# A change to a kernel

A Trainium2 kernel in raw Bass. Each change is traced through the code before it is run; then its result is given, and at the end why.

## The inputs

From the reference program:

~~~python
kernel_name = 'mk_gnn_resnorm_d2_gnn_r32_97d25c'
~~~

The reference program's inputs, by name, type and shape:

~~~text
x: float32 [3125, 256]
src: int32 [50000]
dst: int32 [50000]
edge_weight: float32 [50000]
L0_gnn_W: float32 [512, 256]
L0_gnn_b: float32 [256]
L1_gnn_Wl0: float32 [256, 256]
L1_gnn_Wr0: float32 [256, 256]
L1_gnn_att0: float32 [8, 32]
L1_gnn_b0: float32 [256]
L1_gnn_Wl1: float32 [256, 256]
L1_gnn_Wr1: float32 [256, 256]
L1_gnn_att1: float32 [8, 32]
L1_gnn_b1: float32 [256]
~~~

## The kernel

This version passes the check below. Parts that the changes do not touch are left out, as marked.

~~~python
import concourse.bass as bass
from concourse import mybir
from contextlib import ExitStack
FP32 = mybir.dt.float32
BF16 = mybir.dt.bfloat16
I32 = mybir.dt.int32
ALU = mybir.AluOpType
ACT = mybir.ActivationFunctionType
AX = mybir.AxisListType.X
P = 128
N, D, H, E = 3125, 256, 8, 50000
C = D // H
NT = -(-N // P)
# ... lines 14 to 16 left out
EB = NB + 1
EP = EB * P
G = 4
PAIRS = (NB + 2 * NT - 1) // 2
NI = -(-2 * PAIRS // G) * G
NG = NI // G
IR = NI // G
K = P // H
WG = K // G
NW = -(-NI // K)
RING = 3 * WG
LAG = 2 * WG - 2
LINE = H * (K + 1) + P
NJ = NT - 1
VS = EB // G + NJ
# ... lines 32 to 37 stand in the diff
SKIP = 60000.0
PIECES = 5
# ... lines 40 to 43 left out
    def __init__(self, eng, sem, base=0):
        self.eng, self.sem, self.n = eng, sem, base
# ... lines 46 to 49 left out
def build(nc, x, src, dst, edge_weight, W0, b0, gat, out):
    top = ExitStack()
    def sb(name, shape, dt):
        return top.enter_context(nc.sbuf_tensor(name, shape, dt))
    def dram(name, shape, dt):
        return nc.dram_tensor(name, shape, dt)
    def group_of(value, most):
        return nc.s_assert_within(value, 0, most, skip_runtime_bounds_check_because="visit v is at tile j(v) <= v, and groups + tiles - 1 visits leave v - j(v) < groups")
    def locals_of(q):
        return loc_d[G * q:G * q + G, :].rearrange("g q -> (g q)").rearrange("(a n) -> a n", a=1).broadcast_to([P, G * P])
    def piece(k):
        return slice(k * (NT // PIECES), (k + 1) * (NT // PIECES))
# ... lines 62 to 67 stand in the diff
        k = stage_no[0]
        ctx = ExitStack()
# ... lines 70 to 74 left out
        def sem(name):
            sems.append(nc.alloc_semaphore(name=f"s{k}_{name}"))
            return sems[-1]
        ps = lambda name, shape: ctx.enter_context(nc.psum_tensor(f"p{k}_{name}", shape, FP32))
        return ctx, sem, ps
    with top:
        src_d = dram("src_sorted", [EB, P], FP32)
        dst_d = dram("dst_sorted", [EB, P], FP32)
        prev_d = dram("prev_dst", [EB, P], FP32)
        next_d = dram("next_dst", [EB, P], FP32)
        pos_d = dram("position", [EB, P], FP32)
# ... lines 86 to 91 stand in the diff
        iota_row = sb("iota_row", [P, P], FP32)
        iota_p = sb("iota_p", [P, 1], FP32)
        minus_p = sb("minus_p", [P, 1], FP32)
        ident = sb("ident", [P, P], FP32)
        ones = sb("ones", [P, P], FP32)
        step_no = sb("step_no", [P, G], FP32)
        tile_no = sb("tile_no", [P, NT], FP32)
        X = sb("X", [P, NT * D], FP32)
# ... lines 100 to 108 stand in the diff
        NLOC = sb("NLOC", [P, NI], FP32)
        END = sb("END", [P, NI], FP32)
        SRCI = sb("SRCI", [P, NI], I32)
        JROW = sb("JROW", [1, P], I32)
        JP = sb("JP", [1, NI // 2], I32)
        FIRST = sb("FIRST", [P, P], FP32)
# ... lines 115 to 121 stand in the diff
        WB = sb("WB", [P, 4 * D], FP32)
        VEC = sb("VEC", [P, 3, D], FP32)
        STATS = sb("STATS", [P, NT, 8], FP32)
        MOM = sb("MOM", [P, NT, 2], FP32)
        RSTD = sb("RSTD", [P, NT, 2], FP32)
        x1_d = dram("x1", [NP, D], FP32)
# ... lines 128 to 131 left out
        ctx, sem, ps = stage()
        with ctx:
# ... lines 134 to 171 left out
            rows = [part[:, NT * EB + k * G * P:NT * EB + (k + 1) * G * P].rearrange("p (g q) -> p g q", g=G)[0:IR]
# ... lines 173 to 182 left out
            consts, chain = sem("consts"), sem("chain")
# ... lines 184 to 197 left out
            with nc.Block() as block:
                @block.sync
                def _(sp):
# ... lines 201 to 212 left out
                    sp.dma_start(sup_d[E:E + P, :], gath[:, 0:UW]).then_inc(zeros_stored, 16)
                    sp.dma_start(sup_d[E + P:EP, :], gath[0:EP - E - P, 0:UW]).then_inc(zeros_stored, 16)
# ... lines 215 to 233 left out
                    for q in range(4):
                        sp.dma_start(LBC[:, q, :], locals_of(q)).then_inc(first_in, 16)
# ... lines 236 to 273 left out
                def _(dve):
# ... lines 275 to 335 left out
                    dve.tensor_tensor(RT, ends, CD[:, 0:NT], ALU.subtract).then_inc(ranks_ready, 1)
# ... lines 337 to 376 left out
                def _(act):
                    act.wait_ge(pad_set, 2)
                    load_edges(act, SIi, src, src_in)
                    for k, col in enumerate((NLOC[:, :], None, WGT, RESET, END[:, :])):
                        if col is not None:
                            act.wait_ge(trans, k + 1)
                            act.activation(col, psum_tr[k % 4][:, 0:NI], ACT.Copy).then_inc(evac_act, 1)
                @block.tensor
                def _(pe):
# ... lines 386 to 390 left out
                    pe.matmul(psum_bnd[:, NJ:2 * NJ], ones[:, :], CD[:, NT:NT + NJ], start=True, stop=True).then_inc(bounds_ready, 1)
# ... lines 392 to 395 left out
                    pe.matmul(psum_bnd[:, 0:NJ], ones[:, :], CD[:, 1:1 + NJ], start=True, stop=True).then_inc(offsets_ready, 1)
# ... lines 397 to 411 left out
        ctx, sem, ps = stage()
        with ctx:
            U = gath[:, 0:4 * G * UW].rearrange("p (s g w) -> p s g w", s=4, g=G)
            expd = [ps(f"expd{k}", [P, 2, 512]) for k in range(2)]
            loc_in = [sem(f"loc_in{k}") for k in range(4)]
# ... lines 417 to 431 left out
            XT0 = OH[:, 0, 0:2, :].rearrange("p k q -> p (k q)")
            Wl, Wr, att = gat[0][0:3]
            def linear_at(q):
                t, left = divmod(q - 34, 3)
# ... lines 436 to 447 stand in the diff
                            sp.dma_start(VEC[:, 0, :], b0.rearrange("(a n) -> a n", a=1).broadcast_to([P, D])).then_inc(weights_in, 16)
# ... lines 449 to 451 left out
                        if q == 40:
                            sp.wait_ge(edge_ready, 1)
# ... lines 454 to 460 stand in the diff
                    def resets():
                        dve.memset(RST[:, :, P:P + 1], 0.0)
                        dve.memset(NO_EDGE[:, 0:D], 0.0)
                        dve.memset(NO_EDGE[:, D:XW], -BIG).then_inc(edge_ready, 1)
# ... lines 465 to 472 left out
                    def lines():
                        link(dve.memset(LINES, -BIG))
                        dve.wait_ge(turned, 1)
                        link(dve.tensor_copy(NEAR, low[0:NW, P:P + 1]))
                        dve.tensor_copy(LINES[:, 0:H * (K + 1)].rearrange("p (h k) -> p h k", h=H)[:, :, 1:K + 1],
                                        low[0:NW, 0:P].rearrange("p (h k) -> p h k", h=H))
                        dve.tensor_scalar(LINES[:, H * (K + 1):], iota_row[0:NW, :], NEAR, 0.0, ALU.add, ALU.is_equal).then_inc(lines_ready, 1)
                    def own_weights():
                        WT = OH[:, 1].rearrange("p (k d) q -> p k (d q)", k=2)
# ... lines 482 to 487 left out
                    def scale(q):
# ... lines 489 to 493 left out
                    for q in range(NG):
# ... lines 495 to 498 left out
                        if q == 32:
                            lines()
                        if q >= 4:
                            dve.wait_ge(loc_in[q % 4], 16 * (q // 4))
# ... lines 503 to 508 stand in the diff
                        if q:
                            scale(q - 1)
# ... lines 511 to 518 left out
                def _(pe):
# ... lines 520 to 527 left out
                    for q in range(NG):
                        if 10 <= q < 10 + BANKS:
                            turn_rows(q - 10)
                        if q == 28:
                            pe.wait_ge(lows_ready, 1)
                            pe.transpose(low[0:NW, 0:P], LOWC, ident[:, :])
                            pe.transpose(low[0:NW, P:P + 1], NLOC[0:1, ::K], ident[0:1, 0:1]).then_inc(turned, 1)
                        tiles = tiles_of(pe, 2 * q, 2)
# ... lines 536 to 564 left out
                def _(act):
                    for q in range(NG):
# ... lines 567 to 570 left out
                        for g in range(2):
                            i = G * q + g
# ... lines 573 to 578 stand in the diff
                            if t:
                                act.wait_ge(x_prod, t)
                            act.activation(XT0, low[:, 0:D], ACT.Copy).then_inc(x_flat, 1)
                        if 10 <= q < 10 + BANKS:
                            b = q - 10
# ... lines 584 to 589 stand in the diff
                        pool.wait_ge(u_ready, q + 1)
                        pool.wait_ge(second_half, q + 1)
# ... lines 592 to 597 left out
                    for s in range(4):
                        pool.wait_ge(scattered[s], 64 * len(range(s, NG, 4)))
        ctx, sem, ps = stage()
        with ctx:
# ... lines 602 to 605 left out
            cleared, loc_ready, hot_ready, sum_ready, added = (sem("cleared"), sem("loc_ready"), sem("hot_ready"),
                                                               sem("sum_ready"), sem("added"))
            turns = VS // 4
            sup_rows = sup_d[:, :].rearrange("(m g p) w -> m p g w", g=G, p=P)
            with nc.Block() as block:
# ... lines 611 to 619 left out
                def _(sp):
                    def one(v, s, turn, past):
# ... lines 622 to 625 left out
                        sp.dma_start(U[:, s], sup_rows[bass.ds(m, 1)].rearrange("a p g w -> (a p) g w")).then_inc(rows_in[s], 16)
# ... lines 627 to 631 left out
                def _(dve):
                    def hots(v, s, turn, past):
# ... lines 634 to 636 left out
                        dve.tensor_tensor(LS[:, s % 2, :], U[:, s, :, D], FIRST[:, bass.ds(v, 1)].broadcast_to([P, G]), ALU.subtract).then_inc(loc_ready, 1)
                        dve.wait_ge(loc_ready, v + 1)
                        dve.tensor_tensor(OH[:, s % 2], iota_row[:, :].unsqueeze(1).broadcast_to([P, G, P]),
                                          LS[:, s % 2, :].unsqueeze(2).broadcast_to([P, G, P]), ALU.is_equal).then_inc(hot_ready, 1)
                    def add(v, s, past):
                        j = dve.value_load(JROW[0:1, bass.ds(v, 1)], min_val=0, max_val=NJ)
                        dve.wait_ge(sum_ready, v + 1)
                        if past:
                            dve.wait_ge(added, v)
                        dve.tensor_tensor(SUP[:, bass.ds(j, 1), :], SUP[:, bass.ds(j, 1), :], sums[s][:, 0:D].unsqueeze(1), ALU.add).then_inc(added, 1)
# ... lines 647 to 656 left out
                def _(pe):
                    def one(v, s, turn, past):
                        pe.wait_ge(hot_ready, v + 1)
                        if past == 4:
                            pe.wait_ge(added, v - 3)
                        for g in range(G):
                            ins = pe.matmul(sums[s][:, 0:D], OH[:, s % 2, g, :], U[:, s, g, 0:D], start=(g == 0), stop=(g == G - 1))
# ... lines 664 to 669 stand in the diff
            psum_h, psum_o, psum_l = [[ps(f"{n}{k}", [P, 512]) for k in range(2)] for n in "hol"]
            BORDER = (0, 4, 8, 12, 16, 20, 25)
            PARTS = len(BORDER) - 1
            LEAD = BORDER[2]
            DEEP = 6
# ... lines 675 to 678 left out
            LR = gath[:, 0:2 * DEEP * XW].rearrange("p (s k w) -> p s k w", s=DEEP, k=2)
            XTX = gath[:, 2 * DEEP * XW:2 * DEEP * XW + 2 * D].rearrange("p (s w) -> p s w", s=2)
            FREE = 4 * G * UW + NT * D
            ZR = gath[:, FREE:FREE + DEEP * XW].rearrange("p (s h c) -> p s h c", s=DEEP, h=H)
            XTS = gath[:, FREE + DEEP * XW:FREE + DEEP * XW + 2 * D].rearrange("p (s w) -> p s w", s=2)
            O = work[:, 0:2 * D].rearrange("p (s d) -> p s d", s=2)
            turned_s, turned_x, flat_s, flat_x, prod_h, prod_o = (
# ... lines 686 to 694 stand in the diff
                return a.rearrange("p (h c) -> p h c", c=C)
            with nc.Block() as block:
                @block.sync
                def _(sp):
                    done = 0
                    for t in range(NT):
# ... lines 701 to 704 left out
                        sp.wait_ge(lin_copied, t + 1)
                        sp.dma_start(tab_d[P * t:P * t + P, :], LR[:, t % DEEP, 0, 0:XW]).then_inc(rows_stored[t % DEEP], 16)
# ... lines 707 to 710 left out
                def _(pool):
                    CLEAR = {18: slice(0, 9), 20: slice(9, 17), 22: slice(17, NT)}
                    for t in range(NT):
                        pool.wait_ge(rows_copied, t + 1)
                        if t >= DEEP:
# ... lines 716 to 722 stand in the diff
                @block.scalar
                def _(act):
                    def evacuate(kind, t):
# ... lines 726 to 729 left out
                        act.activation(dst[:, t % 2, :], src[:, 0:D], ACT.Copy).then_inc(flat, 1)
                    def rows(t):
# ... lines 732 to 738 stand in the diff
                            act.wait_ge(self_ready, t - DEEP + 1)
                        act.activation(ZR[:, t % DEEP, :, C], psum_l[t % 2][:, 0:H], ACT.Copy)
                        act.activation(LR[:, t % DEEP, 0, D:XW], psum_l[t % 2][:, 0:H], ACT.Copy).then_inc(lin_copied, 1)
# ... lines 742 to 752 left out
                def _(pe):
# ... lines 754 to 769 left out
                    for i, (kind, t) in enumerate(order):
# ... lines 771 to 780 left out
                        else:
                            if t >= 2:
                                pe.wait_ge(lin_copied, t - 1)
# ... lines 784 to 791 left out
                def _(dve):
# ... lines 793 to 812 left out
                    def own(t):
                        dve.wait_ge(weighted, t + 1)
                        dve.wait_ge(lin_copied, t + 1)
                        dve.tensor_reduce(OWN[:, t, :], ZR[:, t % DEEP], AX, ALU.add).then_inc(self_ready, 1)
                    def tile(t):
                        Zt = ZR[:, t % DEEP, :, 0:C]
                        dve.wait_ge(z_ready, t + 1)
                        dve.scalar_tensor_tensor(Zt, Zt, 0.0, heads(VEC[:, 2, :]), ALU.max, ALU.mult).then_inc(weighted, 1)
# ... lines 821 to 827 left out
                        if kind == "o" and t >= 2:
                            tile(t - 2)
# ... lines 830 to 836 stand in the diff
                expd = [ps(f"expd{k}", [P, 2, 512]) for k in range(2)]
                sums = [ps(f"sums{k}", [P, 512]) for k in range(2)]
# ... lines 839 to 841 left out
                rows = turned[:, P:]
# ... lines 843 to 858 left out
                BOTH = line[0:1, 0:2 * (NEXT + 2)].rearrange("p (b w) -> p b w", b=2)[:, :, 0:KX].rearrange("p b (h k) -> p b h k", h=H)[:, :, :, 0:K]
                ENDS = line[0:1, 2 * NEXT + 4:2 * NEXT + 4 + 2 * P]
# ... lines 861 to 878 stand in the diff
                        return range(t - LAG, t - LAG + 1) if t >= LAG else range(0)
                    return range(min(NG, late + 2 * (t - NG)), min(NG, late + 2 * (t - NG) + 2))
                STEPS = NG + LAG // 2 + 1
                def groups(u):
                    return min(WG, NG - WG * u)
# ... lines 884 to 891 left out
                def slots(q, g0, g1):
                    i = G * (q % RING)
                    return ROWS[:, i + g0:i + g1, :]
                def weigh(eng, q, g0, g1, by):
                    R = slots(q, g0, g1)[:, :, 0:D].rearrange("p g (h c) -> p g h c", h=H)
                    return eng.tensor_tensor(R, R, by.unsqueeze(3).broadcast_to([P, g1 - g0, H, C]), ALU.mult)
                with nc.Block() as block:
                    @block.sync
                    def _(sp):
                        def lines(u):
# ... lines 902 to 907 stand in the diff
                                Wl, Wr, att = gat[layer + 1][0:3]
# ... lines 909 to 912 left out
                        for q in range(NG):
                            if q == NG // 2:
                                ahead(sp)
# ... lines 916 to 923 stand in the diff
                        sp.wait_ge(next_in, 64 if layer < len(gat) - 1 else 16)
                        sp.wait_ge(rows_back, 16)
                    @block.gpsimd
                    def _(pool):
                        def gather(q):
                            if q >= RING:
                                pool.wait_ge(summed, 2 * (q - RING + 1))
                            pool.nop(nofuse=True)
                            for g in range(G):
# ... lines 933 to 945 stand in the diff
                            tiles = tiles_of(pe, 2 * q, 2)
                            pe.wait_ge(gathered[q % RING], 64 * (q // RING + 1))
                            if q >= 2:
                                pe.wait_ge(weighted, q - 1)
# ... lines 950 to 959 stand in the diff
                        for t in range(STEPS):
                            if t + 1 < NG:
# ... lines 962 to 970 left out
                                pe.transpose(FINAL, BWD[:, 0:P], ident[:, :]).then_inc(final, 1)
# ... lines 972 to 978 stand in the diff
                                        pe.wait_ge(added, 2 * a - 1 + k)
                                    for g in (2 * k, 2 * k + 1):
                                        ins = pe.matmul(sums[k][:, 0:RW], OH[:, a % 2, g, :], slots(a, g, g + 1)[:, 0, :], start=(g % 2 == 0), stop=(g % 2 == 1))
                                    ins.then_inc(summed, 1)
# ... lines 983 to 988 left out
                            if u is not None:
                                pe.wait_ge(scored, WG * u + groups(u))
# ... lines 991 to 994 left out
                    def _(dve):
# ... lines 996 to 1000 left out
                        dve.memset(line[:, :], -BIG).then_inc(set_up, 1)
                        def product(q):
                            if q == WG * (NW - 1):
                                dve.memset(SC[:, (NW - 1) % 2, :, G * groups(NW - 1):], -BIG)
                            dve.wait_ge(expanded, q + 1)
# ... lines 1006 to 1010 left out
                            ins.then_inc(weighted, 1)
                        def score(q):
                            k = G * (q % WG)
                            dve.wait_ge(weighted, q + 1)
                            dve.wait_ge(lin_ready, q + 1)
                            dve.tensor_reduce(SC[:, q // WG % 2, :, k:k + G].rearrange("p h k -> p k h"), Tv[:, q % 2], AX, ALU.add).then_inc(scored, 1)
# ... lines 1017 to 1040 left out
                        def shift(u):
# ... lines 1042 to 1044 left out
                            if u:
                                dve.wait_ge(exps, 2 * u)
                            dve.tensor_tensor(SHIFTED[:, 0:n, :], SC[:, u % 2, :, 0:n].rearrange("p h k -> p k h"), TOP, ALU.subtract).then_inc(shifted, 1)
                            dve.tensor_tensor(at_chunk(u, n)[:, :, XW:RW], TOP, END[:, K * u:K * u + n].unsqueeze(2).broadcast_to([P, n, H]),
                                              ALU.mult).then_inc(shifted, 1)
                        def add_sum(a, k, tiles):
                            j = tiles[2 * (a % WG) + k]
                            dve.wait_ge(summed, 2 * a + k + 1)
                            if a or k:
                                dve.wait_ge(added, 2 * a + k)
                            dve.tensor_tensor(ACC[:, bass.ds(j, 1), :], ACC[:, bass.ds(j, 1), :], sums[k][:, 0:RW].unsqueeze(1), ALU.add).then_inc(added, 1)
                        def grow(u, tile):
                            R = ACC[:, bass.ds(tile, 1), 0:D].rearrange("p a (h c) -> p (a h) c", h=H)
                            S = ACC[:, bass.ds(tile, 1), D:XW].rearrange("p a h -> p (a h)")
                            dve.wait_ge(grown, u + 1)
                            dve.wait_ge(added, 2 * WG * u)
# ... lines 1061 to 1069 stand in the diff
                            link(dve.tensor_tensor(WT, WB[:, :].rearrange("p (k n) -> p k n", k=2)[:, :, 0:D],
                                                   VEC[:, 1, :].unsqueeze(1).broadcast_to([P, 2, D]), ALU.mult))
                            dve.tensor_reduce(WA, WT.rearrange("p k (h c) -> p k h c", c=C), AX, ALU.add)
                        tiles = fresh = None
                        for t in range(STEPS):
                            batch = sums_at(t)
# ... lines 1076 to 1089 left out
                            for a in batch:
# ... lines 1091 to 1093 left out
                                dve.wait_ge(exps, 2 * (a // WG) + (2 if last else 1))
                                weigh(dve, a, 2, G, slots(a, 2, G)[:, :, D:XW] if last else EXPS[:, G * (a % WG) + 2:G * (a % WG) + G, :]).then_inc(by_dve, 1)
# ... lines 1096 to 1101 left out
                                if a % WG == 0:
                                    tiles = fresh
# ... lines 1104 to 1110 left out
                            if layer < len(gat) - 1 and t == NG + 1:
                                next_weights()
# ... lines 1113 to 1141 stand in the diff
                        def exponent(u):
                            n = G * groups(u)
                            act.wait_ge(shifted, 2 * u + 2)
                            if u < NW - 1:
                                act.activation(EXPS[:, 0:n, :], SHIFTED[:, 0:n, :], ACT.Exp).then_inc(exps, 1)
                            act.activation(at_chunk(u, n)[:, :, D:XW], SHIFTED[:, 0:n, :], ACT.Exp).then_inc(exps, 1 if u < NW - 1 else 2)
                        def rise(u):
# ... lines 1149 to 1151 left out
                            act.activation(CR[:, 2:2 + H], CR[:, 2:2 + H], ACT.Relu).then_inc(risen, 1)
                        def factor(u):
                            act.wait_ge(risen, u + 1)
# ... lines 1155 to 1190 stand in the diff
                                factor(u)
                                exponent(u)
            ctx, sem, ps = stage()
            with ctx:
                SW = work[:, 0:NT * H].rearrange("p (t h) -> p t h", h=H)
# ... lines 1196 to 1200 left out
                top_ready, exps_ready, chain, shares_ready, own_ready, gelu_in, gelu_ready = (
                    sem("top_ready"), sem("exps_ready"), sem("chain"), sem("shares_ready"), sem("own_ready"), sem("gelu_in"), sem("gelu_ready"))
# ... lines 1203 to 1211 left out
                def shares(dve, link):
# ... lines 1213 to 1216 left out
                    dve.tensor_tensor(SW, OWN[:, :, :], DN, ALU.subtract).then_inc(top_ready, 1)
# ... lines 1218 to 1242 left out
                def gelu(act, k):
                    act.wait_ge(gelu_in, k + 1)
                    act.activation(XL[:, span(k)], XL[:, span(k)], ACT.Gelu).then_inc(gelu_ready, 1)
                if layer < len(gat) - 1:
# ... lines 1247 to 1255 stand in the diff
                    rows_stored = [sem(f"rows_stored{k}") for k in range(DEEP)]
                    def part(at, n):
                        return gath[:, 12 * D + at:12 * D + at + n]
                    LR = part(0, 2 * DEEP * XW).rearrange("p (s k w) -> p s k w", s=DEEP, k=2)
                    ZR = part(2 * DEEP * XW, DEEP * XW).rearrange("p (s h c) -> p s h c", s=DEEP, h=H)
                    def heads(a):
                        return a.rearrange("p (h c) -> p h c", c=C)
                    with nc.Block() as block:
                        @block.sync
                        def _(sp):
                            for t in range(NT):
                                sp.wait_ge(lin_copied, t + 1)
                                sp.dma_start(tab_d[P * t:P * t + P, :], LR[:, t % DEEP, 0, 0:XW]).then_inc(rows_stored[t % DEEP], 16)
# ... lines 1269 to 1271 left out
                        def _(pool):
                            own_parts(pool)
                            for t in range(NT):
                                pool.wait_ge(rows_copied, t + 1)
                                if t >= DEEP:
# ... lines 1277 to 1283 stand in the diff
                                    pool.memset(ACC[:, span(k)], 0.0)
                        @block.scalar
                        def _(act):
                            exponents(act)
                            def evacuate(t):
                                act.wait_ge(transposed, t + 1)
                                if t >= 2:
                                    act.wait_ge(product, t - 1)
                                act.activation(XT[:, t % 2, 0:D], psum_t[t % 2][:, 0:D], ACT.Copy).then_inc(evacuated, 1)
                            gelu(act, 0)
                            evacuate(0)
                            for t in range(NT):
                                if t + 1 < NT:
                                    evacuate(t + 1)
# ... lines 1298 to 1304 stand in the diff
                                    act.wait_ge(self_ready, t - DEEP + 1)
                                act.activation(ZR[:, t % DEEP, :, C], psum_l[t % 2][:, 0:H], ACT.Copy)
                                act.activation(LR[:, t % DEEP, 0, D:XW], psum_l[t % 2][:, 0:H], ACT.Copy).then_inc(lin_copied, 1)
# ... lines 1308 to 1310 left out
                        def _(pe):
                            def transpose(t):
                                if t in BORDER:
                                    pe.wait_ge(x_ready, BORDER.index(t) + 1)
                                if t >= 2:
                                    pe.wait_ge(evacuated, t - 1)
# ... lines 1317 to 1320 left out
                            for t in range(NT):
                                if t + 1 < NT:
                                    transpose(t + 1)
                                pe.wait_ge(evacuated, t + 1)
                                if t >= 2:
                                    pe.wait_ge(lin_copied, t - 1)
# ... lines 1327 to 1332 left out
                                ins.then_inc(product, 1)
                        @block.vector
                        def _(dve):
                            link = Chain(dve, chain)
                            def residual(k):
                                dve.wait_ge(gelu_ready, k + 1)
                                dve.tensor_tensor(Xv[:, span(k)], Xv[:, span(k)], XL[:, span(k)], ALU.add).then_inc(x_ready, 1)
                            def own(t):
                                dve.wait_ge(weighted, t + 1)
                                dve.wait_ge(lin_copied, t + 1)
                                dve.tensor_reduce(OWN[:, t, :], ZR[:, t % DEEP], AX, ALU.add).then_inc(self_ready, 1)
                            def tile(t):
                                Zt = ZR[:, t % DEEP, :, 0:C]
                                dve.wait_ge(z_ready, t + 1)
                                dve.scalar_tensor_tensor(Zt, Zt, 0.0, heads(SLANT), ALU.max, ALU.mult).then_inc(weighted, 1)
# ... lines 1348 to 1371 left out
                else:
# ... lines 1373 to 1376 left out
                    DEEP = 12
                    def joint(t):
                        return sums_x[t // 2 % 6][:, t % 2 * D:(t % 2 + 1) * D]
                    with nc.Block() as block:
# ... lines 1381 to 1394 left out
                        def _(act):
# ... lines 1396 to 1398 left out
                            def scale(k):
                                act.wait_ge(turned_over, k + 1)
                                for t in range(BORDER[k], BORDER[k + 1]):
                                    act.activation(Xv[:, t, :], joint(t), ACT.Identity, bias=MOM[:, t, 1:2], scale=RSTD[:, t, 1:2]).then_inc(normed, 1)
# ... lines 1403 to 1461 left out
    arrays, ins = {}, []
# ... lines 1463 to 1471 left out
~~~

## The check

Each version is built for the chip and then run in the instruction-level simulator with its race detector on. The run must end, and the outputs must be finite and agree with the reference within bounds. A version can fail by a data race, a semaphore race, a deadlock, NaN or inf, wrong values, a read of memory that it has not written, or a refusal by the build. The simulator fills memory that was never written with NaN and refuses most reads of bytes that still belong to an earlier tile. The race detector takes semaphore waits and drains, with what follows from them, as order. Queue order serves between TensorE's matmuls and transposes, except in the row-tile case below; on another engine it does not order a compute instruction's write after an earlier compute instruction's read, whatever the distance. It also counts as data races, when nothing orders them, two engines on one PSUM bank and 32-partition quadrant, reads included; two matmuls from different row tiles of one tiling mode into one bank and quadrant; and two Pool instructions in which different Q7 cores both read or both write the same 16 partitions, the cores being counted from each operand's start partition. A wait on an engine's compute instruction covers its earlier compute instructions. Most reads of SBUF or PSUM bytes last written under another tensor's name are refused, padding included.

## Change 1, to the kernel above

~~~diff
--- before.py
+++ after.py
@@ -32,6 +32,7 @@
 XW = D + H
 RW = D + 2 * H
 UW = D + 1
+PW3 = 3 * D // 2
 BIG = 1.0e30
 NO_EDGE_DST = float(NP + 800)
 NOWHERE = 5000.0
@@ -62,6 +63,14 @@
     def tiles_of(eng, pair, count):
         return nc.values_load_multi_w_load_instructions(JP[0:1, bass.ds(pair, count)], (eng.engine,), min_val=0, max_val=NT - 1,
                                                         skip_runtime_bounds_check_because="a count of tile boundaries, of which there are most")[1]
+    def in_parts(pool, t, rows, rest, parted):
+        pool.tensor_copy(PARTS3[:, t, 0, :], rows).then_inc(parted, 1)
+        pool.wait_ge(parted, 4 * t + 1)
+        pool.tensor_tensor(rest, rows, PARTS3[:, t, 0, :], ALU.subtract).then_inc(parted, 1)
+        pool.wait_ge(parted, 4 * t + 2)
+        pool.tensor_copy(PARTS3[:, t, 1, :], rest).then_inc(parted, 1)
+        pool.wait_ge(parted, 4 * t + 3)
+        pool.tensor_tensor(PARTS3[:, t, 2, :], rest, PARTS3[:, t, 1, :], ALU.subtract).then_inc(parted, 1)
     stage_no = [0]
     def stage():
         stage_no[0] += 1
@@ -86,6 +95,8 @@
         w_d = dram("weight", [EB, P], FP32)
         step_d = dram("step_tables", [1, NI + P], I32)
         loc_d = dram("local_rows", [NI, P], BF16)
+        to_tile_d = dram("hots_by_node", [NG, P, G * P], BF16)
+        of_tile_d = dram("hots_by_edge", [NG, P, G * P], BF16)
         sup_d = dram("rows_by_src", [EP, UW], FP32)
         tab_d = dram("gather_table", [NP + 1, XW], FP32)
         line_d = dram("chunk_lines", [NW, LINE], FP32)
@@ -100,9 +111,10 @@
         Xv = X[:, :].rearrange("p (t d) -> p t d", d=D)
         gath = sb("gath", [P, RING * G * RW], FP32)
         ROWS = gath[:, :].rearrange("p (i w) -> p i w", w=RW)
-        node = sb("node", [P, NT * (RW + D)], FP32)
+        node = sb("node", [P, NT * (RW + PW3)], FP32)
         ACC = node[:, 0:NT * RW].rearrange("p (t w) -> p t w", t=NT)
-        TARGET = node[:, NT * RW:].rearrange("p (t w) -> p t w", t=NT)
+        PARTS3 = node[:, NT * RW:].bitcast(BF16).rearrange("p (t c w) -> p t c w", t=NT, c=3)
+        XL = node[:, NT * (RW + PW3 - D):].rearrange("p (t w) -> p t w", t=NT)
         SUP = node[:, 0:NT * D].rearrange("p (t d) -> p t d", t=NT)
         WGT = node[:, NT * RW:NT * RW + NI]
         POSI = node[:, NT * RW + NI:NT * RW + 2 * NI].bitcast(I32)
@@ -115,7 +127,9 @@
         RST = sb("RST", [P, NW, P + 1], FP32)
         OWN = sb("OWN", [P, NT, H], FP32)
         LBC = sb("LBC", [P, 4, G * P], BF16)
-        OHT = sb("OHT", [P, 2, G * P], FP32)
+        HOTS = sb("HOTS", [P, 2, G * P], FP32)
+        OHT = HOTS
+        EDGE_HOTS = HOTS[:, :, :].rearrange("p s n -> p (s n)").bitcast(BF16).rearrange("p (s n) -> p s n", s=4)
         OH = sb("OH", [P, 2, G, P], FP32)
         work = sb("work", [P, 2 * G * D + 2 * G * (D + H)], FP32)
         T = work[:, 2 * G * D:].rearrange("p (s w) -> p s w", s=2)
@@ -436,12 +450,26 @@
                 return t if left == 0 and 0 <= t < NT else None
             SPARE = ctx.enter_context(nc.sbuf_tensor("spare", [P, NG], FP32))
             scattered = [sem(f"scattered{k}") for k in range(4)]
+            AT = 4 * G * UW + NT * D
+            BY_NODE = gath[:, AT:AT + G * P].bitcast(BF16).rearrange("p (s n) -> p s n", s=2)
+            BY_EDGE = gath[:, AT + G * P:AT + 2 * G * P].bitcast(BF16).rearrange("p (s n) -> p s n", s=2)
+            APART = work[:, 2 * G * D:2 * G * D + G * P]
+            node_hot, apart, edge_hot = sem("node_hot"), sem("apart"), sem("edge_hot")
+            node_kept = [sem(f"node_kept{k}") for k in range(2)]
+            edge_kept = [sem(f"edge_kept{k}") for k in range(2)]
             with nc.Block() as block:
                 @block.sync
                 def _(sp):
+                    def keep(q):
+                        sp.wait_ge(node_hot, q + 1)
+                        sp.dma_start(to_tile_d[q], BY_NODE[:, q % 2, :]).then_inc(node_kept[q % 2], 16)
+                        sp.wait_ge(edge_hot, q + 1)
+                        sp.dma_start(of_tile_d[q], BY_EDGE[:, q % 2, :]).then_inc(edge_kept[q % 2], 16)
                     for q in range(4, NG):
                         sp.wait_ge(hot_ready, q - 3)
+                        sp.wait_ge(node_hot, q - 3)
                         sp.dma_start(LBC[:, q % 4, :], locals_of(q)).then_inc(loc_in[q % 4], 16)
+                        keep(q - 4)
                         if q == 8:
                             WBv = WB[:, :].rearrange("p (k n) -> p k n", k=2)
                             sp.dma_start(W0S.rearrange("p (k n) -> p k n", k=4), W0.rearrange("(k p) n -> p k n", p=P)).then_inc(weights_in, 16)
@@ -454,7 +482,12 @@
                             sp.dma_start(tab_d[NP:NP + 1, :], NO_EDGE).then_inc(lines_stored, 16)
                             sp.wait_ge(lines_ready, 1)
                             sp.dma_start(line_d[:, :], LINES).then_inc(lines_stored, 16)
+                    for q in range(NG - 4, NG):
+                        keep(q)
                     sp.wait_ge(lines_stored, 32)
+                    for k in range(2):
+                        sp.wait_ge(node_kept[k], 16 * len(range(k, NG, 2)))
+                        sp.wait_ge(edge_kept[k], 16 * len(range(k, NG, 2)))
                 @block.vector
                 def _(dve):
                     link = Chain(dve, ch2)
@@ -503,6 +536,9 @@
                         if q >= 2:
                             dve.wait_ge(exp_ready, q - 1)
                         dve.tensor_scalar(OHT[:, q % 2, :], LBC[:, q % 4, :], iota_p[:, 0:1], None, ALU.is_equal).then_inc(hot_ready, 1)
+                        if q >= 2:
+                            dve.wait_ge(node_kept[q % 2], 16 * (q // 2))
+                        dve.tensor_scalar(BY_NODE[:, q % 2, :], LBC[:, q % 4, :], iota_p[:, 0:1], None, ALU.is_equal).then_inc(node_hot, 1)
                         if q >= 4:
                             dve.wait_ge(scattered[q % 4], 64 * (q // 4))
                         dve.tensor_copy(U[:, q % 4, :, D], SRCI[:, G * q:G * q + G]).then_inc(src_ready, 1)
@@ -573,6 +609,12 @@
                             ins = act.activation(U[:, q % 4, g, 0:D], expd[q % 2][:, g // 2, (g % 2) * D:(g % 2 + 1) * D], ACT.Copy,
                                                  scale=WGT[:, i:i + 1])
                         ins.then_inc(u_ready, 1)
+                        if q:
+                            act.wait_ge(edge_hot, q)
+                        for g in range(G):
+                            i = G * q + g
+                            ins = act.activation(APART[:, g * P:(g + 1) * P], iota_row[:, :], ACT.Abs, bias=NLOC[:, i:i + 1])
+                        ins.then_inc(apart, 1)
                         t = linear_at(q)
                         if t is not None:
                             act.wait_ge(x_turned, t + 1)
@@ -584,6 +626,10 @@
                             n = min(4, NW - 4 * b)
                             act.wait_ge(scan_tr, b + 1)
                             act.activation(RST[:, 4 * b:4 * b + n, 0:P], turn[b % 2][:, 0:n * P].rearrange("p (w e) -> p w e", e=P), ACT.Copy).then_inc(scan_ev, 1)
+                        act.wait_ge(apart, q + 1)
+                        if q >= 2:
+                            act.wait_ge(edge_kept[q % 2], 16 * (q // 2))
+                        act.activation(BY_EDGE[:, q % 2, :], APART, ACT.Relu, bias=ones[:, 0:1], scale=-1.0).then_inc(edge_hot, 1)
                 @block.gpsimd
                 def _(pool):
                     for q in range(NG):
@@ -664,6 +710,7 @@
                         ins.then_inc(sum_ready, 1)
                     visits(pe, one)
         XT = gath[:, 8 * D:12 * D].rearrange("p (s w) -> p s w", s=2)
+        REST = gath[:, RING * G * RW - D:RING * G * RW]
         ctx, sem, ps = stage()
         with ctx:
             psum_s, psum_x = ps("s", [P, 512]), ps("x", [P, 512])
@@ -686,9 +733,10 @@
                 sem("turned_s"), sem("turned_x"), sem("flat_s"), sem("flat_x"), sem("prod_h"), sem("prod_o"))
             chain, plus, moments, rooted, normed, stored = (
                 sem("chain"), sem("plus"), sem("moments"), sem("rooted"), sem("normed"), sem("stored"))
-            rows_copied, lin_copied, z_ready, target_copied, weighted, self_ready = (
-                sem("rows_copied"), sem("lin_copied"), sem("z_ready"), sem("target_copied"), sem("weighted"), sem("self_ready"))
+            rows_copied, lin_copied, z_ready, weighted, self_ready = (
+                sem("rows_copied"), sem("lin_copied"), sem("z_ready"), sem("weighted"), sem("self_ready"))
             rows_stored = [sem(f"rows_stored{k}") for k in range(DEEP)]
+            parted = sem("parted")
             def span(k):
                 return slice(BORDER[k], BORDER[k + 1])
             def heads(a):
@@ -716,7 +764,7 @@
                             pool.wait_ge(self_ready, t - DEEP + 1)
                         pool.tensor_tensor(ZR[:, t % DEEP, :, 0:C], heads(LR[:, t % DEEP, 0, 0:D]), heads(LR[:, t % DEEP, 1, 0:D]),
                                            ALU.add).then_inc(z_ready, 1)
-                        pool.tensor_copy(TARGET[:, t, :], LR[:, t % DEEP, 1, 0:D]).then_inc(target_copied, 1)
+                        in_parts(pool, t, LR[:, t % DEEP, 1, 0:D], REST, parted)
                         if t in CLEAR:
                             pool.wait_ge(turned_s, NT)
                             pool.memset(ACC[:, CLEAR[t]], 0.0)
@@ -732,7 +780,7 @@
                         act.wait_ge(prod_o, t + 1)
                         if t >= DEEP:
                             act.wait_ge(rows_stored[t % DEEP], 16 * (t // DEEP))
-                            act.wait_ge(target_copied, t - DEEP + 1)
+                            act.wait_ge(parted, 4 * (t - DEEP + 1))
                             act.wait_ge(z_ready, t - DEEP + 1)
                         act.activation(LR[:, t % DEEP, :, 0:D], psum_o[t % 2][:, :].rearrange("p (k d) -> p k d", k=2), ACT.Copy).then_inc(rows_copied, 1)
                         if t >= DEEP:
@@ -830,7 +878,6 @@
                     tile(NT - 2)
                     tile(NT - 1)
                     own(NT - 1)
-        XL = TARGET
         for layer, (_, _, _, bias) in enumerate(gat):
             ctx, sem, ps = stage()
             with ctx:
@@ -861,18 +908,19 @@
                 DROP = line[0:1, 2 * NEXT + 4 + 2 * P:2 * NEXT + 4 + 2 * P + H]
                 def by_head(a):
                     return a.rearrange("p (h k) -> p h k", h=H)
-                loc_in = [sem(f"loc_in{k}") for k in range(4)]
+                node_in = [sem(f"node_in{k}") for k in range(4)]
+                edge_in = [sem(f"edge_in{k}") for k in range(4)]
                 line_in = [sem(f"line_in{k}") for k in range(2)]
                 next_in, rows_back = sem("next_in"), sem("rows_back")
                 gathered = [sem(f"gathered{k}") for k in range(RING)]
-                hot_t, expanded, lin_ready, weighted, scored = (
-                    sem("hot_t"), sem("expanded"), sem("lin_ready"), sem("weighted"), sem("scored"))
+                expanded, lin_ready, weighted, scored = (
+                    sem("expanded"), sem("lin_ready"), sem("weighted"), sem("scored"))
                 by_row, ends_ready, in_rows, carried, copied, grow_ready = (
                     sem("by_row"), sem("ends_ready"), sem("in_rows"), sem("carried"), sem("copied"), sem("grow_ready"))
                 handed, maxima, final, shifted, exps, grown, risen = (
                     sem("handed"), sem("maxima"), sem("final"), sem("shifted"), sem("exps"), sem("grown"), sem("risen"))
-                near, hots, by_pool, by_dve, summed, added, chain, set_up = (
-                    sem("near"), sem("hots"), sem("by_pool"), sem("by_dve"), sem("summed"), sem("added"), sem("chain"), sem("set_up"))
+                hots, by_act, by_dve, summed, added, chain, set_up = (
+                    sem("hots"), sem("by_act"), sem("by_dve"), sem("summed"), sem("added"), sem("chain"), sem("set_up"))
                 def sums_at(t):
                     late = NG - LAG
                     if t < NG:
@@ -902,6 +950,10 @@
                             if u >= 2:
                                 sp.wait_ge(handed, u - 1)
                             sp.dma_start(LN[0:1, u % 2, :], line_d[u:u + 1, :]).then_inc(line_in[u % 2], 16)
+                        def of_edges(a):
+                            if a >= 4:
+                                sp.wait_ge(hots, a - 3)
+                            sp.dma_start(EDGE_HOTS[:, a % 4, :], of_tile_d[a]).then_inc(edge_in[a % 4], 16)
                         def ahead(sp):
                             sp.dma_start(VEC[:, 0, :], bias.rearrange("(a n) -> a n", a=1).broadcast_to([P, D])).then_inc(next_in, 16)
                             if layer < len(gat) - 1:
@@ -916,8 +968,12 @@
                             if q % WG == 0 and q:
                                 lines(q // WG - 1)
                             if q >= 4:
-                                sp.wait_ge(hot_t, q - 3)
-                            sp.dma_start(LBC[:, q % 4, :], locals_of(q)).then_inc(loc_in[q % 4], 16)
+                                sp.wait_ge(expanded, q - 3)
+                            sp.dma_start(LBC[:, q % 4, :], to_tile_d[q]).then_inc(node_in[q % 4], 16)
+                            if q >= LAG:
+                                of_edges(q - LAG)
+                        for a in range(NG - LAG, NG):
+                            of_edges(a)
                         lines(NW - 1)
                         sp.wait_ge(expanded, NG)
                         sp.dma_start(XL, tab_d[0:NP, 0:D].rearrange("(t p) d -> p t d", p=P)).then_inc(rows_back, 16)
@@ -933,13 +989,8 @@
                                 i = G * q + g
                                 pool.indirect_dma_start(ROWS[:, i % (RING * G), 0:XW], None, tab_d[:, :],
                                                         bass.IndirectOffsetOnAxis(SRCI[:, i:i + 1], 0)).then_inc(gathered[q % RING], 16)
-                        for q in range(NG + RING - 2):
-                            a = q - RING + 2
-                            if a >= 0:
-                                pool.wait_ge(exps, 2 * (a // WG) + 2)
-                                weigh(pool, a, 0, 2, slots(a, 0, 2)[:, :, D:XW]).then_inc(by_pool, 1)
-                            if q < NG:
-                                gather(q)
+                        for q in range(NG):
+                            gather(q)
                     @block.tensor
                     def _(pe):
                         def expand(q):
@@ -950,10 +1001,11 @@
                             for k in range(2):
                                 pe.matmul(expd[q % 2][:, k, :].rearrange("p (g n) -> p g n", g=2), ident[:, :], slots(q, 2 * k, 2 * k + 2)[:, :, 0:D],
                                           start=True, stop=False)
-                            pe.wait_ge(hot_t, q + 1)
+                            pe.wait_ge(node_in[q % 4], 16 * (q // 4 + 1))
                             for g in range(G):
-                                ins = pe.matmul(expd[q % 2][:, g // 2, (g % 2) * D:(g % 2 + 1) * D], OHT[:, q % 2, g * P:(g + 1) * P],
-                                                TARGET[:, bass.ds(tiles[g // 2], 1), :], start=False, stop=(g % 2 == 1))
+                                for c in range(3):
+                                    ins = pe.matmul(expd[q % 2][:, g // 2, (g % 2) * D:(g % 2 + 1) * D], LBC[:, q % 4, g * P:(g + 1) * P],
+                                                    PARTS3[:, bass.ds(tiles[g // 2], 1), c, :], start=False, stop=(g % 2 == 1 and c == 2))
                             ins.then_inc(expanded, 1)
                         pe.wait_ge(set_up, 1)
                         expand(0)
@@ -972,7 +1024,7 @@
                             for a in sums_at(t):
                                 pe.wait_ge(hots, a + 1)
                                 pe.wait_ge(exps, 2 * (a // WG) + 2)
-                                pe.wait_ge(by_pool, a + 1)
+                                pe.wait_ge(by_act, a + 1)
                                 pe.wait_ge(by_dve, a + 1)
                                 for k in range(2):
                                     if a:
@@ -1061,9 +1113,8 @@
                             dve.tensor_tensor(R, R, GROW[:, :].unsqueeze(2).broadcast_to([P, H, C]), ALU.mult)
                             link(dve.tensor_tensor(S, S, GROW[:, :], ALU.mult))
                         def next_weights():
-                            WT = OHT[:, 0, :].rearrange("p (k d) -> p k d", k=2)
+                            WT = LBC[:, :, :].rearrange("p s n -> p (s n)").bitcast(FP32)[:, 0:2 * D].rearrange("p (k d) -> p k d", k=2)
                             dve.wait_ge(next_in, 64)
-                            dve.wait_ge(hot_t, NG)
                             dve.wait_ge(expanded, NG)
                             dve.tensor_scalar(VEC[:, 2, :], VEC[:, 1, :], 1.0 - SLOPE, None, ALU.mult)
                             link(dve.tensor_scalar(VEC[:, 1, :], VEC[:, 1, :], SLOPE, None, ALU.mult))
@@ -1113,29 +1164,23 @@
                     @block.scalar
                     def _(act):
                         Tv = T.rearrange("p s (g h c) -> p s g h c", g=G, h=H)
-                        def hot(q):
-                            act.wait_ge(loc_in[q % 4], 16 * (q // 4 + 1))
-                            if q >= 2:
-                                act.wait_ge(expanded, q - 1)
-                            act.activation(OHT[:, q % 2, :], LBC[:, q % 4, :], ACT.Abs, bias=minus_p[:, 0:1]).then_inc(near, 1)
-                        def hot_end(q, n):
-                            act.wait_ge(near, n)
-                            act.activation(OHT[:, q % 2, :], OHT[:, q % 2, :], ACT.Relu, bias=ones[:, 0:1], scale=-1.0).then_inc(hot_t, 1)
                         def relu(q):
                             act.wait_ge(gathered[q % RING], 64 * (q // RING + 1))
                             if q >= 2:
                                 act.wait_ge(scored, q - 1)
                             act.activation(Tv[:, q % 2, :, :, C], slots(q, 0, G)[:, :, D:XW], ACT.Copy).then_inc(lin_ready, 1)
                         def own(a):
+                            act.wait_ge(edge_in[a % 4], 16 * (a // 4 + 1))
                             if a >= 2:
                                 act.wait_ge(summed, 2 * (a - 1))
-                            for g in range(G):
-                                i = G * a + g
-                                ins = act.activation(OH[:, a % 2, g, :], iota_row[:, :], ACT.Abs, bias=NLOC[:, i:i + 1])
-                            ins.then_inc(near, 1)
-                        def own_end(a, n):
-                            act.wait_ge(near, n)
-                            act.activation(OH[:, a % 2], OH[:, a % 2], ACT.Relu, bias=ones[:, 0:1], scale=-1.0).then_inc(hots, 1)
+                            act.activation(OH[:, a % 2].rearrange("p g n -> p (g n)"), EDGE_HOTS[:, a % 4, :], ACT.Copy).then_inc(hots, 1)
+                        def weigh_own(a):
+                            act.wait_ge(exps, 2 * (a // WG) + 2)
+                            for g in range(2):
+                                R = slots(a, g, g + 1)[:, 0, :]
+                                for h in range(H):
+                                    ins = act.activation(R[:, h * C:(h + 1) * C], R[:, h * C:(h + 1) * C], ACT.Copy, scale=R[:, D + h:D + h + 1])
+                            ins.then_inc(by_act, 1)
                         def ends(u):
                             act.wait_ge(carried, u + 1)
                             act.activation(ENDS.rearrange("p (b h k) -> p b h k", b=2, h=H), BOTH, ACT.Copy).then_inc(copied, 1)
@@ -1155,36 +1200,19 @@
                             act.activation(GROW[:, :], CR[:, 2:2 + H], ACT.Exp, scale=-1.0).then_inc(grown, 1)
                         act.wait_ge(set_up, 1)
                         relu(0)
-                        n = 0
-                        for q in range(2):
-                            n += 1
-                            hot(q)
-                            hot_end(q, n)
                         for t in range(STEPS):
-                            now = n
                             batch = sums_at(t)
-                            if t + 2 < NG:
-                                n += 1
-                                hot(t + 2)
-                            for a in batch[:1]:
-                                n += 1
-                                own(a)
                             if t + 1 < NG:
                                 relu(t + 1)
-                            if t + 2 < NG:
-                                now += 1
-                                hot_end(t + 2, now)
                             for a in batch[:1]:
-                                now += 1
-                                own_end(a, now)
+                                own(a)
+                                weigh_own(a)
                             u = chunk_at(t, 1)
                             if u is not None:
                                 ends(u)
                             for a in batch[1:]:
-                                n += 1
                                 own(a)
-                                now += 1
-                                own_end(a, now)
+                                weigh_own(a)
                             u = chunk_at(t, 2)
                             if u is not None:
                                 rise(u)
@@ -1247,9 +1275,9 @@
                     psum_t = [ps(f"t{k}", [P, 512]) for k in range(2)]
                     psum_o = [ps(f"o{k}", [P, 512]) for k in range(2)]
                     psum_l = [ps(f"l{k}", [P, 512]) for k in range(2)]
-                    x_ready, transposed, evacuated, product, rows_copied, lin_copied, target_copied = (
+                    x_ready, transposed, evacuated, product, rows_copied, lin_copied, parted = (
                         sem("x_ready"), sem("transposed"), sem("evacuated"), sem("product"),
-                        sem("rows_copied"), sem("lin_copied"), sem("target_copied"))
+                        sem("rows_copied"), sem("lin_copied"), sem("parted"))
                     z_ready, weighted, self_ready = sem("z_ready"), sem("weighted"), sem("self_ready")
                     DEEP = 6
                     GELUS = (0, 2, 7, 13)
@@ -1277,7 +1305,7 @@
                                     pool.wait_ge(self_ready, t - DEEP + 1)
                                 pool.tensor_tensor(ZR[:, t % DEEP, :, 0:C], heads(LR[:, t % DEEP, 0, 0:D]), heads(LR[:, t % DEEP, 1, 0:D]),
                                                    ALU.add).then_inc(z_ready, 1)
-                                pool.tensor_copy(TARGET[:, t, :], LR[:, t % DEEP, 1, 0:D]).then_inc(target_copied, 1)
+                                in_parts(pool, t, LR[:, t % DEEP, 1, 0:D], REST, parted)
                                 if t + 1 in BORDER:
                                     k = BORDER.index(t + 1) - 1
                                     pool.wait_ge(gelu_in, k + 1)
@@ -1298,7 +1326,7 @@
                                 act.wait_ge(product, t + 1)
                                 if t >= DEEP:
                                     act.wait_ge(rows_stored[t % DEEP], 16 * (t // DEEP))
-                                    act.wait_ge(target_copied, t - DEEP + 1)
+                                    act.wait_ge(parted, 4 * (t - DEEP + 1))
                                     act.wait_ge(z_ready, t - DEEP + 1)
                                 act.activation(LR[:, t % DEEP, :, 0:D], psum_o[t % 2][:, :].rearrange("p (k d) -> p k d", k=2), ACT.Copy).then_inc(rows_copied, 1)
                                 if t >= DEEP:
~~~

### Trace

1. Hunks in order.
 - Constants and helper: `PW3` = 384; `in_parts` writes `PARTS3` and `rest`, four `parted` increments a tile.
 - DRAM `to_tile_d`, `of_tile_d`, each [110, 128, 512] BF16.
 - SBUF: `node` grows to NT*(272+384); `PARTS3` and `XL` are views of it; `HOTS` replaces `OHT`, with a four-slot BF16 view `EDGE_HOTS`.
 - Stage 2: `BY_NODE`, `BY_EDGE` in `gath`, `APART` in `work`; `keep` on SP; new DVE and ACT instructions; semaphores `node_hot`, `apart`, `edge_hot`, `node_kept`, `edge_kept`.
 - `REST`: last 256 columns of `gath`.
 - Projection stages: `target_copied` becomes `parted`.
 - Layer stage: LBC is loaded from `to_tile_d`, EDGE_HOTS from `of_tile_d`; Pool's `weigh` goes, ACT's `weigh_own` comes with `by_act`; expand takes three BF16 matmuls; `next_weights` moves its WT to LBC; ACT's `hot` functions go.

2. Numbers: NT=25, NB=391, PAIRS=220, NI=440, NG=110, K=16, WG=4, NW=28, RING=12, LAG=6, STEPS=114. Chunk 27 holds only groups 108 and 109.

3. Space. `node` is 25*656*4 = 65600 bytes, 12800 more. Adding the printed top-level tensors (gath 52224, X 25600, work 16640, RST 14448 and the rest) gives about 204812 bytes, and `SPARE` adds 440. The Trainium skill's SBUF page gives about 208 KiB usable, 212992. More than 7 KiB remains on the printed part; other tensors stand in left-out lines.

4. Does the XL overlay lose data? PARTS3 tile t covers node columns 6800+384t to 7184+384t; XL tile s starts at 10000+256s. Tile t reaches XL tiles s < 1.5(t+1)-12.5, which never exceeds t+1: t=0 none, t=24 up to s=24. XL tile t was read by `residual` before `x_ready`, then transposed, evacuated, multiplied and copied before Pool's `rows_copied` wait. The final XL load waits `expanded, NG`. This closes.

5. `in_parts` for t=0: increments 1, 2, 3, 4, each operation waiting for its predecessor. For t=1 the REST write follows the wait for 5, which covers increment 4, the last read of REST. ACT at t=6 waits `parted` 4, so LR slot 0 is released. REST at 12800..13056 clears XTS, which ends at 12608, and the later ZR, which ends at 7824.

6. Stage 2. BY_NODE and BY_EDGE cover gath columns 10512..11536, above U's 4112; other stage-2 aliases are left out.
 - DVE at q=2 waits `node_kept[0]` 16, which `keep(0)` raises; SP reaches it at its first trip (q=4), after `hot_ready` 1 and `node_hot` 1. `keep(0)` also needs `edge_hot` 1, which ACT gives at q=0.
 - ACT at q waits for keep(q-2), which needs only trip q-2 of DVE and ACT.
 - The last four `keep` calls and the waits 16*55 drain everything.
 - APART: trip q waits `edge_hot` q before rewriting, and the Relu waits `apart` q+1.
 No cycle appears.

7. Expand operands. LBC and PARTS3 are both BF16, and accumulation is FP32 in PSUM. `start=True` on the identity matmul clears its bank, and the twelve matmuls then accumulate. The LBC slot is refilled only after `expanded, q-3`. The three parts carry 24 bits or so, so the values stay close.

8. `weigh_own`. It writes slots 0 and 1, columns 0:D, reading D:XW, which ACT's own `exponent` writes; `exps, 2*(a // WG) + 2` orders that. PE's earlier reads of the slots precede through `expanded`, DVE's `scored`, `shifted` and `exponent`. Gather reuse waits `summed`, which follows `by_act`. No race. But ACT now waits in its own queue for an exponent that it must itself have issued earlier: for a=4u, at t=4u+6, `exponent(u)` must come at step 4u+5 or before, since `weigh_own(batch[0])` stands before `rise`, `factor` and `exponent` in a step.

9. When is each chunk handled? `chunk_at` is left out. Scores of chunk u finish with group 4u+3, and stages 0, 1, 2 are taken by PE's score handling, `ends` and `rise`. One step per stage gives 4u+3, 4u+4, 4u+5, which just fits step 8. For the tail, chunk 27 has its last score at step 109, and a=108 is weighed first in step 112 (`late` = 104; t=110: 104, 105; t=111: 106, 107; t=112: 108, 109). So `exponent(27)` must be at step 111 at the latest, and by one step per stage `ends(27)` at step 110.

10. SP's tail. Can SP deliver line 27 in time? After q=109 it runs `for a in range(NG - LAG, NG): of_edges(a)` and only then `lines(NW - 1)`. `of_edges(109)` does `sp.wait_ge(hots, a - 3)`, that is 106, which needs `own(105)`. The old code loaded line 27 straight after group 109's LBC load.

11. Where is `own(105)` on ACT? At t=110 the batch is 104, 105. ACT does `own(104)`, `weigh_own(104)`, then `ends(u)` for `chunk_at(110, 1)`, and only then `own(105)`. If that chunk is 27, `ends(27)` waits `carried` 28. The line that the carry takes for chunk 27 comes from `line_d[27]` through LN, so the carry cannot be made without `line_in`. The cycle is: `ends(27)` <- carried <- line 27 <- SP after `of_edges(109)` <- hots 106 <- `own(105)`, behind `ends(27)` on ACT's queue. The Trainium skill's PSUM page says ScalarE's queue is strict FIFO, so `own(105)` cannot pass.

12. Could another placement escape? With `ends(27)` one step later, at 111, `own(105)` is free; but then `exponent(27)` falls at 112, behind `weigh_own(108)`, which waits `exps` 56 from it: again a cycle. Only a tail that puts `ends` and `exponent` of chunk 27 both in step 111 would escape both of these cycles. The left-out `chunk_at` could do that, though nothing printed shows it. The readers of LN are also left out.

13. Steady state for comparison: `lines(26)` is issued at q=108, after `of_edges(101)`, which needs `own(97)` at t=103, well before step 108. So only the tail is tight.

14. `next_weights` at t=111: `expanded, NG` shows that every LBC load was consumed; its FP32 view is 512 of 1024 columns. Clean.

15. Weighing: data ordering and operands close wherever printed. The tail of SP's queue and ACT's new self-wait squeeze chunk 27 from both sides, and either natural timing of `chunk_at` ends in mutual waiting. The forecast is a deadlock, with the left-out schedule as the remaining doubt.

Verdict before the run: it deadlocks (chance of passing: 30 in 100).

### Result

The version deadlocked.

~~~text
DeadlockException: Deadlock detected!
simulate(): machine quiescent with 14 timeline(s) still parked — deadlock:
  Core 0: DVE waits for SP, SP waits for ACT, ACT waits for DVE.
  The program has branches, so an instruction said to be still to come may never run.
  Core 0: DVE is stuck at I-25092 (EventSemaphore, just before kernel.py:1081): s5_line_in1 (Sem109) is 208 and must be >= 224. SP I-11179 (DMACopy, kernel.py:952) would add 16, but comes 1 instruction after I-11177, where SP is stuck.
  Core 0: SP is stuck at I-11177 (DMACopy, kernel.py:956): s5_hots (Sem141) is 105 and must be >= 106. ACT I-27977 (Activation, kernel.py:1176) would add 1, but comes 2 instructions after I-27974, where ACT is stuck; 4 more instructions would add to it.
  Core 0: ACT is stuck at I-27974 (Activation, kernel.py:1186): s5_carried (Sem131) is 27 and must be >= 28. DVE I-25097 (TensorCopy, kernel.py:1084) would add 1, but comes 4 instructions after I-25092, where DVE is stuck.
  Core 0: PE is stuck at I-20910 (Matmult, kernel.py:1033): s5_added (Sem145) is 207 and must be >= 208. DVE I-25100 (TensorTensor, kernel.py:1107) would add 1, but comes 7 instructions after I-25092, where DVE is stuck; 12 more instructions would add to it.
  Core 0: PL is stuck at I-28096 (EventSemaphore, just before kernel.py:81): ba
~~~

## Trying a fix

Steps 10 and 11 found this cycle. `s5_line_in1` at 208 lacks line 27, SP holds at `s5_hots` 105 of 106 in `of_edges(109)`, and ACT holds at `s5_carried` 27 of 28. A repair can issue `lines(NW - 1)` before the tail's `of_edges` waits.

~~~diff
--- before.py
+++ after.py
@@ -973,7 +973,7 @@
                             if q >= LAG:
                                 of_edges(q - LAG)
+                        lines(NW - 1)
                         for a in range(NG - LAG, NG):
                             of_edges(a)
-                        lines(NW - 1)
                         sp.wait_ge(expanded, NG)
                         sp.dma_start(XL, tab_d[0:NP, 0:D].rearrange("(t p) d -> p t d", p=P)).then_inc(rows_back, 16)
~~~

Line 27 now waits only for `handed` 26, as before the change, so DVE can make `carried` 28 and ACT can reach `own(105)`. The message places `ends(27)` at step 110; `exponent(27)` then likely falls at 111, ahead of `weigh_own(108)` at 112. No space or count changes. The remaining risk is a later fault in the BF16 products, in step 12's self-wait or in the next projection stage. Chance of passing: 81 in 100.

The patched version passed the check.

The run confirms that the cycle is gone and that nothing later fails the check; the patched version was not run on a chip. The patch cures the fault and keeps the whole change. Edge loads 104 to 109 now stand behind the wait for `handed` 26. "before the tail's `of_edges` waits" is earlier than needed: before `of_edges(109)` is enough. "waits only for `handed` 26" omits `of_edges(103)` ahead, which needs hots 100. The placing of `exponent(27)` was a guess at left-out lines.

## Why change 1 failed

The deciding rule is queue order: SP and ACT each execute their waits in the order in which the code issues them, so a load that needs nothing from `own(105)` still waits for it when it is issued behind a wait for it. Before the change SP waited on no `hots`, and `lines(NW - 1)` followed the q loop at once. A chip would hang too, since the Trainium skill's page on debugging hangs lists unsatisfiable semaphore waits as a cause of hangs; not run there.

The trace in hindsight. The forecast was right. Step 11 decided it, with step 10 supplying SP's half. Steps 9, 11 and 12 rested on the left-out `chunk_at`, and step 11 also on the left-out readers of LN. The result settles the two points of step 11: `ends(27)` comes before `own(105)`, and DVE waits for `line_in1` on the way to `carried`. Step 12's alternative, `exponent(27)` behind `weigh_own(108)` at step 112, was conditional; since the patched version passes, it does not have that cycle.

To carry over. When new DMA loads that wait on a late consumer join an issuing queue, check the loop's body and its tail: for each older load now queued behind them, follow whether the release that a new load waits for itself waits, directly or through other engines, for that older load.
